# A change to a kernel

A Trainium2 kernel in raw Bass. Each change is traced through the code before it is run; then its result is given, and at the end why.

## The inputs

From the reference program:

~~~python
kernel_name = 'mk_hybrid_d1_jaxref_r8_99d317'
~~~

The reference program's inputs, by name, type and shape:

~~~text
L0_attn_a_x: float32 [16, 512, 128]
L0_attn_a_qkv_w: float32 [128, 384]
L0_attn_a_qkv_b: float32 [384]
L0_attn_a_out_w: float32 [128, 128]
L0_attn_a_out_b: float32 [128]
L0_attn_b_W_in: float32 [512, 128]
L0_attn_b_W_x: float32 [40, 256]
L0_attn_b_W_dt: float32 [256, 8]
L0_attn_b_b_dt: float32 [256]
L0_attn_b_A_log: float32 [256, 16]
L0_attn_b_W_bc: float32 [32, 256]
L0_attn_b_W_zy: float32 [256, 256]
L0_attn_b_W_mix: float32 [256, 256]
L0_attn_b_D: float32 [256]
L0_attn_b_ln_gamma: float32 [256]
L0_attn_b_ln_beta: float32 [256]
L0_attn_b_W_out: float32 [128, 256]
L0_ffn_router_w: float32 [8, 128]
L0_ffn_gate_w: float32 [8, 128, 256]
L0_ffn_gate_b: float32 [8, 256]
L0_ffn_up_w: float32 [8, 128, 256]
L0_ffn_up_b: float32 [8, 256]
L0_ffn_down_w: float32 [8, 256, 128]
L0_ffn_down_b: float32 [8, 128]
~~~

## The kernel

This version passes the check below. Parts that the changes do not touch are left out, as marked.

~~~python
from contextlib import ExitStack
import numpy as np
import concourse.bass as bass
from concourse import mybir
P = 128
F32 = mybir.dt.float32
BF16 = mybir.dt.bfloat16
U32 = mybir.dt.uint32
ALU = mybir.AluOpType
ACT = mybir.ActivationFunctionType
AX = mybir.AxisListType.X
B, T, DM = 16, 512, 128
TB = T // P
NH, HD = 16, 8
HG = 4
SCALE = HD ** -0.5
PARTS = 3
SLOTS = PARTS * PARTS
QR = SLOTS * HD
BIAS = 96
K_SLOTS = ((5, 7), (1, 8), (2, 4))
QUAD = 4
NE, DF = 8, 256
FB = DF // P
DI, NS, DR = 256, 16, 8
DB = DI // P
GC = 32
NK = P // GC
NCB = DI // GC
NM = NS // NK
NG = NM * NCB
NP = NG // 2
QP = NP // NM
PROD = 8
ITERS, STEP, EPS = 8, 0.99, 1e-5
TH = T // 2
HB = TH // P
RING = (0, 1, 2, 4)
NHID = 4
PE_Z, PE_X, PE_V, PE_BC, PE_U, PE_D, PE_C = 3, 5, 7, 10, 11, 12, 15
DVE_VAR, DVE_NORM, DVE_Y, DVE_BC, DVE_BCN, DVE_DU = 3, 4, 7, 9, 10, 11
FIRST_C = 4
AHEAD = 2
MAX_AT = 3
PE_START, ACT_START = (1, 2, 3), (4, 7)
DVE_START = ((1,), (2,), (3,), (4, 5), (6,), (7,), (8,), (9,))
BATCH = 2
NB = NP // BATCH
LAG = 3
SUM_AT = (3, 6, 8, 11, 14)
LATE_AT = (1, 2, 2)
class Place:
    def __init__(self, seq, section, turn=0):
        self.seq, self.section, self.turn = seq, section, turn
class Signal:
    def __init__(self, sem, before, turn, behind, unit=1):
        self.sem, self.n, self.unit = sem, (before, turn, behind), unit
        self.seen = [0, 0, 0]
        self.total = before + ITERS * turn + behind
    def up(self, at):
        self.seen[at.section] += 1
        return self.unit
    def count(self, at, k):
        before, turn, _ = self.n
        skipped = (0, before, before + ITERS * turn)[at.section]
        value = at.seq * (self.total * self.unit) + (skipped + k) * self.unit
        return value + at.turn * (turn * self.unit) if at.section == 1 else value
    def last(self, at):
        return self.count(at, self.seen[at.section])
def hybrid_kernel(nc, t, out):
    with ExitStack() as ctx:
        sems = []
        def sb(name, shape, dt=F32):
            return ctx.enter_context(nc.sbuf_tensor(name, shape, dt))
        def signal(name, before=0, turn=0, behind=0, unit=1):
            s = Signal(ctx.enter_context(nc.semaphore(name)), before, turn, behind, unit)
            sems.append((name, s))
            return s
        ps = ctx.enter_context(nc.psum_tensor("ps", [P, 8, 512], F32))
        WEIGHTS = {
# ... lines 81 to 113 left out
        def piece(n):
            at, used[0] = used[0], used[0] + n
            assert used[0] <= NG * T
            return region[:, at:at + n]
# ... lines 118 to 125 left out
        def ring(at, n):
            return work[:, at * T:(at + n) * T].rearrange("p (k t) -> p k t", t=T)
# ... lines 128 to 152 left out
        hid = ring(2, 4).rearrange("p (e f) t -> p e f t", f=FB)
        acc = work[:, 6 * T:7 * T].rearrange("p (b c) -> p b c", b=TB)
        xT = ring(0, DB)
        yT = sb("yT", [P, DB, T + 1])
        x_mixed = sb("x_mixed", [P, TB, DI])
        skip_u = sb("skip_u", [P, 2, HB, DI])
        x_bc = sb("x_bc", [P, TB, 2 * NS])
        dtlow = sb("dtlow", [DR + 1, T])
        cT = dtlow[0:NE]
        delta = sb("delta", [P, TB, DI])
        sp = [scr[:, 1024 * k:1024 * (k + 1)] for k in range(4)]
        bcq = sb("bcq", [P, HB, 2, NS])
        bcn = sb("bcn", [P, 2, HB, 2, NS])
# ... lines 166 to 177 left out
        loaded = ctx.enter_context(nc.semaphore("loaded"))
        prepared = ctx.enter_context(nc.semaphore("prepared"))
        prep_a = ctx.enter_context(nc.semaphore("prep_a"))
        prepared_v = ctx.enter_context(nc.semaphore("prepared_v"))
        x_loaded = signal("x_loaded", 1, unit=16)
        x_free = signal("x_free", 1)
        experts_loaded = ctx.enter_context(nc.semaphore("experts_loaded"))
        out_ready = signal("out_ready", behind=1)
        stored = signal("stored", behind=1, unit=16)
        vchain = signal("vchain", 50, 12, 20)
        class Norm:
            def __init__(self, name, *n):
                self.var = signal(name + "_var", *n)
                self.std = signal(name + "_std", *n)
                self.xn = signal(name + "_xn", *(TB * k for k in n))
                self.turned = signal(name + "_turned", *n)
                self.xnT = signal(name + "_xnT", *n)
# ... lines 195 to 251 left out
        y_ready = signal("y_ready", 1, 2, 2)
        front = (2, 2, 0)
        bc_done = signal("bc_done", *front)
        ss_done = signal("ss_done", *front)
        nrm_done = signal("nrm_done", *front)
        bc_normed = signal("bc_normed", *front)
        u_done = signal("u_done", *front)
        du_done = signal("du_done", *front)
        skip_done = signal("skip_done", *front)
        c_rep = signal("c_rep", *front)
        c_copied = signal("c_copied", *front)
        filled = signal("filled", NM + 1, 2 * NM, NM - 1)
        scan = (1, 2, 1)
        b_done = signal("b_done", *(NP * n for n in scan))
        scanned = signal("scanned", *(NP * n for n in scan))
# ... lines 267 to 283 left out
        bank = lambda n: ps[:, n, :]
# ... lines 285 to 289 left out
        half6 = ps[:, 6, :].rearrange("p (b c) -> p b c", b=HB)
# ... lines 291 to 299 left out
        def _(eng):
# ... lines 301 to 308 left out
            for dst, name in ((gate_w, "gate_w"), (up_w, "up_w"), (down_w, "down_w")):
                eng.dma_start(dst[:], t[name]).then_inc(experts_loaded, 16)
            def keep_ends(at, ks):
                for p in range(NP):
                    eng.wait_ge(scanned.sem, scanned.count(at, NP * ks + p + 1))
                    eng.dma_start(
                        hend[:, 2 * p:2 * p + 2],
                        hst[:, p % NHID, :].rearrange("p (s t) -> p s t", s=2)[:, :, TH - 1],
                        allow_slow_non_contiguous=True).then_inc(ended[p % NHID].sem, ended[p % NHID].up(at))
            def loop_ends(b):
                keep_ends(Place(b, 0), 0)
                with eng.Fori(0, ITERS) as i:
                    keep_ends(Place(b, 1, i), 1)
# ... lines 322 to 341 left out
        def _(eng):
# ... lines 343 to 444 left out
            def mixture(at, coming=None):
                turn_norm(at, n_moe, blocks(4))
                eng.wait_ge(experts_loaded, 16 * 3)
                eng.wait_ge(n_moe.xnT.sem, n_moe.xnT.count(at, 1))
                for tb in range(TB):
                    mm = eng.matmul(ps[:, 5, tb * NE:(tb + 1) * NE], xnT[:, tb * P:(tb + 1) * P],
                                    w["router"][:], start=(tb == 0), stop=(tb == TB - 1))
                mm.then_inc(routed.sem, routed.up(at))
                def into(u):
                    e, f = divmod(u, FB)
                    if u >= 2:
                        eng.wait_ge(silued.sem, silued.count(at, u - 1))
                    mm = eng.matmul(bank(u % 2), gate_w[:, e, f * P:(f + 1) * P], xnT[:],
                                    start=True, stop=True)
                    mm.then_inc(gated.sem, gated.up(at))
                    if u >= 2:
                        eng.wait_ge(hidden.sem, hidden.count(at, u - 1))
                    mm = eng.matmul(bank(2 + u % 2), up_w[:, e, f * P:(f + 1) * P], xnT[:],
                                    start=True, stop=True)
                    mm.then_inc(upped.sem, upped.up(at))
                def down(e):
                    eng.wait_ge(hidden.sem, hidden.count(at, FB * (e + 1)))
                    if e >= 2:
                        eng.wait_ge(summed.sem, summed.count(at, e - 1))
                    for tb in range(TB):
                        for f in range(FB):
                            mm = eng.matmul(blocks(6 + e % 2)[:, tb, :],
                                            hid[:, e % 2, f, tb * P:(tb + 1) * P],
                                            down_w[:, e, f, :], start=(tb == 0 and f == 0),
                                            stop=(tb == TB - 1 and f == FB - 1))
                    mm.then_inc(downed.sem, downed.up(at))
                for u in range(4):
                    into(u)
                eng.wait_ge(r_comb.sem, r_comb.count(at, 1))
                for tb in range(TB):
                    mm = eng.transpose(ps[0:NE, 5, tb * P:(tb + 1) * P], rt[:, 7, tb, :], ident[:])
                mm.then_inc(c_turned.sem, c_turned.up(at))
                eng.wait_ge(comb_copied.sem, comb_copied.count(at, 1))
                for tb in range(TB):
                    mm = eng.matmul(blocks(4)[:, tb, :], cT[:, tb * P:(tb + 1) * P], down_b[:],
                                    start=(tb == 0), stop=(tb == TB - 1))
                mm.then_inc(biased.sem, biased.up(at))
                for e in range(NE):
                    down(e)
                    if e < NE - 2:
                        into(2 * e + 4)
                        into(2 * e + 5)
                    if coming is not None and e in PE_START:
                        start(coming, PE_START.index(e))
# ... lines 494 to 541 left out
            def tokens(hf, tb, shift=1):
                at = (hf * HB + tb) * P + shift
                return slice(at, at + P)
            def front_x(at, hf, kf):
                if at.section or kf:
                    eng.wait_ge(c_copied.sem, c_copied.count(at, kf))
                for tb in range(HB):
                    eng.matmul(ps[:, 7, tb * 32:(tb + 1) * 32], ident[:], x_bc[:, hf * HB + tb, :],
                               start=(tb == 0), stop=False)
                for tb in range(HB):
                    eng.matmul(half6[:, tb, :], ident[:], x_mixed[:, hf * HB + tb, :],
                               start=(tb == 0), stop=False)
            def front_bc(at, hf, kf):
                eng.wait_ge(y_ready.sem, y_ready.count(at, kf + 1 if at.section else 1))
                for tb in range(HB):
                    for h in range(DB):
                        mm = eng.matmul(ps[:, 7, tb * 32:(tb + 1) * 32], yT[:, h, tokens(hf, tb, 0)],
                                        w["w_bc"][:, h, :], start=False,
                                        stop=(tb == HB - 1 and h == DB - 1))
                mm.then_inc(bc_done.sem, bc_done.up(at))
            def front_u(at, hf, kf):
                for tb in range(HB):
                    for h in range(DB):
                        mm = eng.matmul(half6[:, tb, :], yT[:, h, tokens(hf, tb)], mix_y[:, h, :],
                                        start=False, stop=(tb == HB - 1 and h == DB - 1))
                mm.then_inc(u_done.sem, u_done.up(at))
            def front_c(at, hf, kf):
                eng.wait_ge(bc_normed.sem, bc_normed.count(at, kf + 1))
                eng.wait_ge(skip_done.sem, skip_done.count(at, kf + 1))
                for m in range(NM):
                    for tb in range(HB):
                        c = m % 2 * TH + tb * P
                        for k in range(NK):
                            n = NK * m + k
                            mm = eng.matmul(
                                ps[GC * k:GC * (k + 1), 6 + m // 2, c:c + P],
                                bcn[:, hf, tb, 1, n:n + 1].broadcast_to([P, GC]), ident[:],
                                start=(m % 2 == 0 and tb == 0), stop=(m % 2 == 1 and tb == HB - 1))
                mm.then_inc(c_rep.sem, c_rep.up(at))
            def back_d(at, hf):
                for tb in range(HB):
                    eng.matmul(half5[:, tb, :], ident[:], skip_u[:, hf, tb, :],
                               start=(tb == 0), stop=False)
            def back_z(at, hf, kb):
                eng.wait_ge(ysc_copied.sem, ysc_copied.count(at, kb + 1))
                for tb in range(HB):
                    for h in range(DB):
                        mm = eng.matmul(half5[:, tb, h * P:(h + 1) * P],
                                        yscT[:, h, tb * P:(tb + 1) * P], ident[:], start=False,
                                        stop=(tb == HB - 1 and h == DB - 1))
                mm.then_inc(z_done.sem, z_done.up(at))
            def back_v(at, hf, kb):
                eng.wait_ge(v_done.sem, v_done.count(at, kb + 1))
                for h in range(DB):
                    for tb in range(HB):
                        mm = eng.transpose(ps[:, 5, h * TH + tb * P:h * TH + (tb + 1) * P],
                                           vn[:, tb, h * P:(h + 1) * P], ident[:])
                mm.then_inc(vt_done.sem, vt_done.up(at))
            def sum_states(at, ks, j):
                eng.wait_ge(prod_done.sem, prod_done.count(at, NP * ks + BATCH * (j + 1)))
                for q in range(4):
                    p = BATCH * j + q // 2
                    mm = eng.matmul(ps[GC * q:GC * (q + 1), 3, j % 2 * TH:(j % 2 + 1) * TH],
                                    w["sel"][:], prod[:, p % PROD, q % 2 * TH:(q % 2 + 1) * TH],
                                    start=(j == 0), stop=(j == NB - 1))
                mm.then_inc(nsummed.sem, nsummed.up(at))
# ... lines 608 to 616 left out
            def scan_unit(at, hf, ks, kb, kf):
                other = 1 - hf
                follows = kb is not None
                for p in range(NP):
                    if p % QP == 0:
                        eng.wait_ge(filled.sem, filled.count(at, NM * ks + p // QP + (0 if follows else 1)))
                    if p >= 4 or follows:
                        eng.wait_ge(scanned.sem, scanned.count(at, NP * ks + p - 3))
                    scan_input(at, p)
                    if follows:
                        for k in range(LAG):
                            if p == LATE_AT[k]:
                                sum_states(at, ks - 1, NB - LAG + k)
                    if p == PE_Z and follows:
                        back_z(at, other, kb)
                    if p == PE_X and kf is not None:
                        front_x(at, other, kf)
                    if p in SUM_AT:
                        sum_states(at, ks, SUM_AT.index(p))
                    if p == PE_V and follows:
                        back_v(at, other, kb)
                    if p == PE_BC and kf is not None:
                        front_bc(at, other, kf)
                    if p == PE_U and kf is not None:
                        front_u(at, other, kf)
                    if p == PE_D:
                        if kf is None:
                            eng.wait_ge(y_ready.sem, y_ready.count(at, 1))
                            for e in range(DB):
                                gate_y(0, e)
                        back_d(at, hf)
                    if kf is None and p == PE_D - 2:
                        gate_x()
                    if p == PE_C and kf is not None:
                        front_c(at, other, kf)
                if kf is None:
                    for j in range(NB - LAG, NB):
                        sum_states(at, ks, j)
            def gate_y(hf, e):
                for h in range(DB):
                    mm = eng.matmul(ps[:, 6 + e, hf * TH:(hf + 1) * TH],
                                    w["w_zy"][:, h, e * P:(e + 1) * P],
                                    yT[:, h, hf * TH:(hf + 1) * TH],
                                    start=False, stop=(hf == 1 and h == DB - 1))
                return mm
            def gate_x():
                for e in range(DB):
                    eng.matmul(bank(6 + e), w["w_in"][:, DI + e * P:DI + (e + 1) * P], xnT[:],
                               start=True, stop=False)
            def ssm_output(at):
                eng.wait_ge(y_ready.sem, y_ready.count(at, 2))
                for e in range(DB):
                    gate_y(1, e).then_inc(z2_done.sem, z2_done.up(at))
                for h in range(DB):
                    eng.wait_ge(gy_done.sem, gy_done.count(at, h + 1))
                    for tb in range(TB):
                        mm = eng.matmul(blocks(2)[:, tb, :], gy[:, h, tb * P:(tb + 1) * P],
                                        w["w_out"][:, h, :], start=(tb == 0 and h == 0),
                                        stop=(tb == TB - 1 and h == DB - 1))
                mm.then_inc(o2_done.sem, o2_done.up(at))
# ... lines 677 to 680 left out
            with eng.Fori(0, B) as b:
# ... lines 682 to 686 left out
                with eng.Fori(0, ITERS) as i:
                    turn = Place(b, 1, i)
                    scan_unit(turn, 1, 0, 0, 0)
                    scan_unit(turn, 0, 1, 1, 1)
                at = Place(b, 2)
                scan_unit(at, 1, 0, 0, None)
                back_z(at, 1, 1)
                back_v(at, 1, 1)
                ssm_output(at)
                mixture(at, Place(b + 1, 0))
        @block.scalar
        def _(eng):
            def root(at, n):
                eng.wait_ge(n.var.sem, n.var.count(at, 1))
                eng.activation(std[:], meanvar[:, :, 1], ACT.Sqrt, bias=eps[:]
                    ).then_inc(n.std.sem, n.std.up(at))
            def copy_turned(at, n, dst, src):
                eng.wait_ge(n.turned.sem, n.turned.count(at, 1))
                eng.activation(dst, src, ACT.Copy).then_inc(n.xnT.sem, n.xnT.up(at))
            def start(at, step):
                if step == 0:
# ... lines 708 to 710 left out
                if step >= 2:
# ... lines 712 to 714 left out
                    eng.activation(qk_slots[:, 0, :, s + 1:s + 3, :],
                                   qk_slots[:, 0, :, s:s + 1, :].broadcast_to([P, TB * NH, 2, HD]),
                                   ACT.Copy).then_inc(repeated_a.sem, repeated_a.up(at))
            def attention(at):
                def copy_head(h):
                    eng.wait_ge(qk_turned.sem, qk_turned.count(at, h + 1))
                    if h == 0:
                        eng.wait_ge(heads_zero.sem, heads_zero.count(at, 1))
                    if h >= QUAD:
                        eng.wait_ge(rescored.sem, rescored.count(at, TB * (h - QUAD + 1)))
                    eng.activation(heads[0:QR, h % QUAD], turned, ACT.Copy
                                   ).then_inc(qk_copied.sem, qk_copied.up(at))
                def copy_max(h):
                    eng.wait_ge(max_turned.sem, max_turned.count(at, h + 1))
                    eng.activation(heads[BIAS:BIAS + 2, h % QUAD, 0], ps[BIAS:BIAS + 2, 6, :],
                                   ACT.Copy).then_inc(max_copied.sem, max_copied.up(at))
                def exp(h, kb):
                    eng.wait_ge(rescored.sem, rescored.count(at, TB * h + kb + 1))
                    if h >= HG and h % HG == 0:
                        eng.wait_ge(weighed.sem, weighed.count(at, h - HG + kb + 1))
                    eng.activation(probsT[:, h % HG, kb, :], bank(3 + (TB * h + kb) % 2), ACT.Exp,
                                   scale=SCALE).then_inc(exped.sem, exped.up(at))
                def copy_out(c):
                    eng.wait_ge(weighed.sem, weighed.count(at, TB * (c + 1)))
                    eng.activation(oT, bank(7), ACT.Copy).then_inc(o_copied.sem, o_copied.up(at))
                copy_head(0)
                copy_head(1)
                for h in range(NH + AHEAD + 2):
                    behind = h - AHEAD
                    for b in range(TB):
                        if b == MAX_AT and 1 <= h <= NH and h % 2 == 0:
                            copy_max(h - 1)
                        if 0 <= behind < NH:
                            exp(behind, b)
                    if behind >= HG and behind % HG == 0:
                        copy_out(behind // HG - 1)
                    if h + 2 < NH:
                        copy_head(h + 2)
                eng.wait_ge(a_turned.sem, a_turned.count(at, 1))
                eng.activation(attnT, bank(7), ACT.Copy).then_inc(a_copied.sem, a_copied.up(at))
            def mixture(at, coming=None):
                root(at, n_moe)
                copy_turned(at, n_moe, xnT[:], bank(4))
                eng.wait_ge(r_shift.sem, r_shift.count(at, 1))
                eng.activation(rt[:, 1], rt[:, 0], ACT.Exp).then_inc(r_exp.sem, r_exp.up(at))
                def silu(u):
                    e, f = divmod(u, FB)
                    eng.wait_ge(gated.sem, gated.count(at, u + 1))
                    if u >= 2:
                        eng.wait_ge(hidden.sem, hidden.count(at, u - 1))
                    eng.activation(gs[:, u % 2, :], bank(u % 2), ACT.Silu,
                                                 bias=w["gate_b"][:, e, f:f + 1]
                                                     ).then_inc(silued.sem, silued.up(at))
                for u in range(4):
                    silu(u)
                eng.wait_ge(c_turned.sem, c_turned.count(at, 1))
                eng.activation(cT, ps[0:NE, 5, :], ACT.Copy
                    ).then_inc(comb_copied.sem, comb_copied.up(at))
                for u in range(4, NE * FB):
                    silu(u)
                    if coming is not None and u in ACT_START:
                        start(coming, ACT_START.index(u))
                if coming is not None:
                    for step in range(len(ACT_START), 2 + PARTS):
                        start(coming, step)
            def ssm_inputs(at):
                root(at, n_ssm)
                copy_turned(at, n_ssm, xnT[:], bank(4))
                for h in range(DB):
                    eng.wait_ge(xT_done.sem, xT_done.count(at, h + 1))
                    eng.activation(xT[:, h, :], bank(5 + h), ACT.Copy
                        ).then_inc(xT_copied.sem, xT_copied.up(at))
                eng.wait_ge(dt_done.sem, dt_done.count(at, 1))
                eng.activation(dtlow[0:DR, :], ps[0:DR, 4, :], ACT.Copy
                    ).then_inc(dt_copied.sem, dt_copied.up(at))
                eng.wait_ge(dl_done.sem, dl_done.count(at, 1))
                eng.activation(sp[1], ps[:, 5:7, :].rearrange("p h t -> p (h t)"), ACT.Abs
                               ).then_inc(dl_abs.sem, dl_abs.up(at))
                eng.wait_ge(dl_abs.sem, dl_abs.count(at, 1))
                eng.activation(sp[1], sp[1], ACT.Exp, scale=-1.0).then_inc(dl_exp.sem, dl_exp.up(at))
                eng.wait_ge(dl_exp.sem, dl_exp.count(at, 1))
                eng.activation(sp[3], sp[1], ACT.Ln, bias=one[:]).then_inc(dl_ln.sem, dl_ln.up(at))
                eng.wait_ge(xmix_done.sem, xmix_done.count(at, 1))
                eng.activation(x_bc[:].rearrange("p b c -> p (b c)"), ps[:, 7, 0:P], ACT.Copy)
                eng.activation(x_mixed[:].rearrange("p b c -> p (b c)"),
                               ps[:, 0:2, :].rearrange("p k c -> p (k c)"), ACT.Copy
                               ).then_inc(x_mixed_a.sem, x_mixed_a.up(at))
                front_root(at, 0, 0)
                for cb in range(NCB):
                    eng.wait_ge(dl_rep.sem, dl_rep.count(at, cb + 1))
                    for m in range(NM):
                        g = NCB * m + cb
                        ins = eng.activation(da[:, :, g, :], bank(RING[cb % 4]).rearrange(
                            "p (f t) -> p f t", f=2), ACT.Exp,
                                             scale=decay[:, g:g + 1])
                    ins.then_inc(da_ready.sem, da_ready.up(at))
                    if cb == FIRST_C + 1:
                        front_c(at, 0, 0)
            def front_root(at, hf, kf):
                eng.wait_ge(ss_done.sem, ss_done.count(at, kf + 1))
                eng.activation(nrm[:], ss[:], ACT.Sqrt).then_inc(nrm_done.sem, nrm_done.up(at))
            def front_c(at, hf, kf):
                eng.wait_ge(c_rep.sem, c_rep.count(at, kf + 1))
                eng.activation(crep[:, hf].rearrange("p m t -> p (m t)"),
                               ps[:, 6:8, :].rearrange("p k c -> p (k c)"), ACT.Copy
                               ).then_inc(c_copied.sem, c_copied.up(at))
            def fill(at, hf, m, tb):
                for k in range(NK):
                    n = NK * m + k
                    ins = eng.activation(
                        scan_in[:, m, tb, :, k, :], du[:, hf, tb, :].rearrange("p (e c) -> p e c", c=GC),
                        ACT.Copy, scale=bcn[:, hf, tb, 0, n:n + 1])
                return ins
            def front_fill(at, hf, ks, kf):
                eng.wait_ge(du_done.sem, du_done.count(at, kf + 1))
                eng.wait_ge(bc_normed.sem, bc_normed.count(at, kf + 1))
                eng.wait_ge(b_done.sem, b_done.count(at, NP * ks + QP))
                fill(at, hf, 0, 0)
                fill(at, hf, 0, 1).then_inc(filled.sem, filled.up(at))
                front_c(at, hf, kf)
            def back_sum(at, hf, kb):
                eng.wait_ge(nsummed.sem, nsummed.count(at, LAG + NB * kb))
                eng.activation(yscT[:].rearrange("p h t -> p (h t)"), bank(3),
                                                 ACT.Copy).then_inc(ysc_copied.sem, ysc_copied.up(at))
            def back_keep(at, hf, kb):
                for h in range(DB):
# ... lines 841 to 843 left out
            def back_root(at, hf, kb):
                eng.wait_ge(zvar.sem, zvar.count(at, kb + 1))
                eng.activation(std[:, 0:HB], meanvar[:, 0:HB, 1], ACT.Sqrt, bias=eps[:]
                    ).then_inc(zstd.sem, zstd.up(at))
            def back_v(at, hf, kb):
                eng.wait_ge(znmr.sem, znmr.count(at, kb + 1))
                for tb in range(HB):
                    ins = eng.activation(vn[:, tb, :], half5[:, tb, :], ACT.Identity,
                                         bias=nmr[:, tb:tb + 1], scale=rstd[:, tb:tb + 1])
                ins.then_inc(v_done.sem, v_done.up(at))
            def back_last(at, hf, kb):
                eng.wait_ge(vt_done.sem, vt_done.count(at, kb + 1))
                for h in range(DB):
                    ins = eng.activation(yT[:, h, hf * TH + 1:(hf + 1) * TH + 1],
                                         ps[:, 5, h * TH:(h + 1) * TH], ACT.Identity,
                                         bias=w["beta"][:, h:h + 1], scale=w["gamma"][:, h:h + 1])
                ins.then_inc(y_ready.sem, y_ready.up(at))
            def scan_unit(at, hf, ks, kb, kf):
                other = 1 - hf
                eng.wait_ge(b_done.sem, b_done.count(at, NP * (ks - 1) + 2 * QP))
                fill(at, hf, 1, 0)
                back_sum(at, other, kb)
                fill(at, hf, 1, 1).then_inc(filled.sem, filled.up(at))
                if kf is not None:
                    back_keep(at, other, kb)
                back_root(at, other, kb)
                eng.wait_ge(b_done.sem, b_done.count(at, NP * (ks - 1) + 3 * QP))
                fill(at, hf, 2, 0)
                back_v(at, other, kb)
                fill(at, hf, 2, 1).then_inc(filled.sem, filled.up(at))
                eng.wait_ge(b_done.sem, b_done.count(at, NP * (ks - 1) + 4 * QP))
                fill(at, hf, 3, 0)
                if kf is not None:
                    front_root(at, other, kf)
                fill(at, hf, 3, 1).then_inc(filled.sem, filled.up(at))
                if kf is not None:
                    front_fill(at, other, ks, kf)
                else:
                    back_last(at, other, kb)
            def ssm_output(at):
                for e in range(DB):
                    eng.wait_ge(z2_done.sem, z2_done.count(at, e + 1))
                    eng.activation(gz[:, e, :], bank(6 + e), ACT.Silu
                                   ).then_inc(z2_silu.sem, z2_silu.up(at))
# ... lines 888 to 890 left out
            begin_with(start, 2 + PARTS)
            with eng.Fori(0, B) as b:
                at = Place(b, 0)
                attention(at)
                mixture(at)
                ssm_inputs(at)
                front_root(at, 1, 1)
                front_fill(at, 1, 0, 1)
                with eng.Fori(0, ITERS) as i:
                    turn = Place(b, 1, i)
                    scan_unit(turn, 1, 0, 0, 0)
                    scan_unit(turn, 0, 1, 1, 1)
                at = Place(b, 2)
                scan_unit(at, 1, 0, 0, None)
# ... lines 905 to 911 left out
        def _(eng):
            def hold(eng):
                holds.append(len(holds))
                eng.memset(held[:, holds[-1]:holds[-1] + 1], 0.0)
            holds = []
            def moments(at, src, done, nb=TB, vchain=vchain):
                for tb in range(nb):
                    ins = eng.bn_stats(stats[:, tb, :], src[:, tb, :])
                ins.then_inc(vchain.sem, vchain.up(at))
                eng.wait_ge(vchain.sem, vchain.last(at))
                hold(eng)
                for tb in range(nb):
                    ins = eng.bn_aggr(meanvar[:, tb, :], stats[:, tb, :])
                ins.then_inc(done.sem, done.up(at))
            def norm(at, n, src):
                moments(at, src, n.var)
                scale(at, n, src, vchain)
# ... lines 929 to 1009 left out
            def attention(at):
# ... lines 1011 to 1048 left out
                eng.tensor_tensor(x_res[:], blocks(6), x_res[:], ALU.add
                    ).then_inc(x1_ready.sem, x1_ready.up(at))
            def mixture(at, dst, ready, coming=None):
                norm(at, n_moe, x_res)
                eng.wait_ge(routed.sem, routed.count(at, 1))
# ... lines 1054 to 1139 left out
                if ready is not None:
                    eng.memset(rs[:, 0], 0.0).then_inc(ready.sem, ready.up(at))
            def ssm_inputs(at):
                norm(at, n_ssm, x_res)
                eng.memset(yT[:], 0.0).then_inc(y_ready.sem, y_ready.up(at))
                eng.wait_ge(dl_abs.sem, dl_abs.count(at, 1))
                eng.tensor_scalar(sp[0], ps[:, 5:7, :].rearrange("p h t -> p (h t)"), 0.0, None, ALU.max
                                  ).then_inc(dl_relu.sem, dl_relu.up(at))
                eng.wait_ge(dl_exp.sem, dl_exp.count(at, 1))
                eng.tensor_scalar(sp[2], sp[1], 1.0, None, ALU.add)
                flat = delta[:].rearrange("p b c -> p (b c)")
                eng.tensor_scalar(flat, sp[1], -0.5, 1.0, ALU.mult, ALU.add
                                  ).then_inc(vchain.sem, vchain.up(at))
                eng.wait_ge(vchain.sem, vchain.last(at))
                eng.scalar_tensor_tensor(out=sp[2], in0=sp[2], scalar=-1.0, in1=sp[1],
                                         op0=ALU.add, op1=ALU.subtract
                                             ).then_inc(vchain.sem, vchain.up(at))
                eng.wait_ge(vchain.sem, vchain.last(at))
                eng.tensor_tensor(sp[2], sp[2], flat, ALU.mult).then_inc(vchain.sem, vchain.up(at))
                eng.wait_ge(vchain.sem, vchain.last(at))
                eng.tensor_tensor(sp[2], sp[0], sp[2], ALU.subtract).then_inc(vchain.sem, vchain.up(at))
                eng.wait_ge(vchain.sem, vchain.last(at))
                eng.wait_ge(dl_ln.sem, dl_ln.count(at, 1))
                eng.tensor_tensor(flat, sp[2], sp[3], ALU.add).then_inc(dl_ready.sem, dl_ready.up(at))
                eng.wait_ge(dl_ready.sem, dl_ready.count(at, 1))
                front_bc(at, 0, 0)
                front_norm(at, 0, 0)
                front_du(at, 0, 0)
                eng.wait_ge(bc_normed.sem, bc_normed.count(at, 1))
                eng.wait_ge(du_done.sem, du_done.count(at, 1))
                for m in range(NM):
                    for tb in range(HB):
                        ins = eng.tensor_tensor(
                            scan_in[:, m, tb],
                            du[:, 0, tb, :].rearrange("p (e o c) -> p e o c", o=1, c=GC
                                                      ).broadcast_to([P, NCB, NK, GC]),
                            bcn[:, 0, tb, 0, NK * m:NK * (m + 1)].rearrange(
                                "p (o k u) -> p o k u", o=1, u=1).broadcast_to([P, NCB, NK, GC]),
                            ALU.mult)
                    ins.then_inc(filled.sem, filled.up(at))
            def cut_decay(at):
                eng.wait_ge(da_ready.sem, da_ready.count(at, NCB))
                eng.memset(da[:, 0, :, 0], 0.0).then_inc(da_cut.sem, da_cut.up(at))
                eng.wait_ge(da_cut.sem, da_cut.count(at, 1))
            def front_bc(at, hf, kf):
                eng.wait_ge(bc_done.sem, bc_done.count(at, kf + 1))
                both = ps[:, 7, 0:HB * 2 * NS]
                flat = bcq[:].rearrange("p b k n -> p (b k n)")
                eng.tensor_copy(flat, both).then_inc(vchain.sem, vchain.up(at))
                eng.wait_ge(vchain.sem, vchain.last(at))
                eng.tensor_tensor(flat, both, flat, ALU.mult).then_inc(vchain.sem, vchain.up(at))
                eng.wait_ge(vchain.sem, vchain.last(at))
                eng.tensor_reduce(ss[:], bcq[:].rearrange("p b k n -> p (b k) n"),
                                                 AX, ALU.add).then_inc(ss_done.sem, ss_done.up(at))
            def front_norm(at, hf, kf):
                eng.wait_ge(nrm_done.sem, nrm_done.count(at, kf + 1))
                eng.tensor_scalar(rn[:], nrm[:], EPS, None, ALU.max).then_inc(vchain.sem, vchain.up(at))
                eng.wait_ge(vchain.sem, vchain.last(at))
                eng.reciprocal(rn[:], rn[:]).then_inc(vchain.sem, vchain.up(at))
                eng.wait_ge(vchain.sem, vchain.last(at))
                eng.tensor_tensor(
                    bcn[:, hf].rearrange("p b k n -> p (b k) n"),
                    ps[:, 7, 0:HB * 2 * NS].rearrange("p (v n) -> p v n", n=NS),
                    rn[:].rearrange("p (v o) -> p v o", o=1).broadcast_to([P, HB * 2, NS]), ALU.mult
                        ).then_inc(bc_normed.sem, bc_normed.up(at))
            def front_du(at, hf, kf):
                eng.wait_ge(u_done.sem, u_done.count(at, kf + 1))
                eng.tensor_tensor(du[:, hf], half6, delta[:, hf * HB:(hf + 1) * HB, :],
                                                 ALU.mult).then_inc(du_done.sem, du_done.up(at))
                eng.tensor_tensor(
                    skip_u[:, hf], half6,
                    w["skip"][:].rearrange("p (o c) -> p o c", o=1).broadcast_to([P, HB, DI]),
                    ALU.mult).then_inc(skip_done.sem, skip_done.up(at))
            def back_var(at, hf, kb):
                eng.wait_ge(z_done.sem, z_done.count(at, kb + 1))
                moments(at, half5, zvar, HB)
            def back_norm(at, hf, kb):
                eng.wait_ge(zstd.sem, zstd.count(at, kb + 1))
                eng.reciprocal(rstd[:, 0:HB], std[:, 0:HB]).then_inc(vchain.sem, vchain.up(at))
                eng.wait_ge(vchain.sem, vchain.last(at))
                eng.scalar_tensor_tensor(
                    out=nmr[:, 0:HB], in0=meanvar[:, 0:HB, 0], scalar=-1.0, in1=rstd[:, 0:HB],
                    op0=ALU.mult, op1=ALU.mult).then_inc(znmr.sem, znmr.up(at))
            def back_y(at, hf, kb):
                eng.wait_ge(vt_done.sem, vt_done.count(at, kb + 1))
                eng.wait_ge(ytmp_done.sem, ytmp_done.count(at, kb + 1))
                for h in range(DB):
                    ins = eng.scalar_tensor_tensor(
                        out=yT[:, h, hf * TH + 1:(hf + 1) * TH + 1], in0=ps[:, 5, h * TH:(h + 1) * TH],
                        scalar=gamma_s[:, h:h + 1], in1=ytmp[:, h, :], op0=ALU.mult, op1=ALU.add)
                ins.then_inc(y_ready.sem, y_ready.up(at))
            def scan_unit(at, hf, ks, kb, kf):
                other = 1 - hf
                follows = kb is not None
                for p in range(NP):
                    eng.wait_ge(b_done.sem, b_done.count(at, NP * ks + p + 1))
                    if p >= NHID or follows:
                        eng.wait_ge(prod_done.sem, prod_done.count(at, NP * ks + p - NHID + 1))
                    end = ended[p % NHID]
                    if hf == 0:
                        if p >= NHID:
                            eng.wait_ge(end.sem, end.count(at, p // NHID))
                        eng.tensor_tensor_scan(
                            hst[:, p % NHID, :],
                            da[:, 0, 2 * p:2 * p + 2, :].rearrange("p s t -> p (s t)"),
                            bank(RING[p % 4]), 0.0, ALU.mult, ALU.add
                            ).then_inc(scanned.sem, scanned.up(at))
                    else:
                        if p < NHID:
                            eng.wait_ge(end.sem, end.count(at, 0))
                        for s in range(2):
                            half = slice(s * TH, (s + 1) * TH)
                            ins = eng.tensor_tensor_scan(
                                hst[:, p % NHID, half], da[:, 1, 2 * p + s, :],
                                ps[:, RING[p % 4], half], hend[:, 2 * p + s:2 * p + s + 1],
                                ALU.mult, ALU.add)
                        ins.then_inc(scanned.sem, scanned.up(at))
                    if follows:
                        if p == DVE_VAR:
                            back_var(at, other, kb)
                        if p == DVE_NORM:
                            back_norm(at, other, kb)
                        if p == DVE_Y and kf is not None:
                            back_y(at, other, kb)
                    if kf is not None:
                        if p == DVE_BC:
                            front_bc(at, other, kf)
                        if p == DVE_BCN:
                            front_norm(at, other, kf)
                        if p == DVE_DU:
                            front_du(at, other, kf)
            def ssm_output(at):
                for e in range(DB):
                    eng.wait_ge(z2_silu.sem, z2_silu.count(at, e + 1))
                    eng.tensor_tensor(gy[:, e, :], gz[:, e, :], yT[:, e, 1:T + 1], ALU.mult
                                      ).then_inc(gy_done.sem, gy_done.up(at))
                eng.wait_ge(o2_done.sem, o2_done.count(at, 1))
                eng.tensor_tensor(x_res[:], blocks(2), x_res[:], ALU.add
                    ).then_inc(x3_ready.sem, x3_ready.up(at))
                eng.wait_ge(x3_ready.sem, x3_ready.count(at, 1))
# ... lines 1280 to 1312 left out
                back_var(at, 1, 1)
                back_norm(at, 1, 1)
                ssm_output(at)
                mixture(at, x_out, out_ready, Place(b + 1, 0))
        @block.gpsimd
        def _(eng):
            def scan_unit(at, hf, ks, ready, follows):
                if not follows:
                    eng.wait_ge(stored.sem, stored.count(at, 1))
                    eng.wait_ge(da_cut.sem, da_cut.count(at, 1))
                for p in range(NP):
                    eng.wait_ge(scanned.sem, scanned.count(at, NP * ks + p + 1))
                    if p == 0:
                        eng.wait_ge(c_copied.sem, c_copied.count(at, ready))
                    if p % BATCH == 0 and (p >= PROD or follows):
                        eng.wait_ge(nsummed.sem, nsummed.count(
                            at, NB * ks + (p - PROD) // BATCH + 1 + (LAG if follows else 0)))
                    eng.tensor_tensor(
                        prod[:, p % PROD, :].rearrange("p (s t) -> p s t", s=2),
                        hst[:, p % NHID, :].rearrange("p (s t) -> p s t", s=2),
                        crep[:, hf, p // QP, :].rearrange("p (o t) -> p o t", o=1).broadcast_to([P, 2, TH]),
                        ALU.mult).then_inc(prod_done.sem, prod_done.up(at))
            eng.wait_ge(loaded, 16 * n_loads)
            with eng.Fori(0, B) as b:
                at = Place(b, 0)
                scan_unit(at, 0, 0, 1, False)
                with eng.Fori(0, ITERS) as i:
                    turn = Place(b, 1, i)
                    scan_unit(turn, 1, 0, 0, True)
                    scan_unit(turn, 0, 1, 1, True)
                scan_unit(Place(b, 2), 1, 0, 0, True)
        for name, s in sems:
            assert tuple(s.seen) == tuple(s.n), (name, s.seen, s.n)
def _rows(a):
    return np.ascontiguousarray(a.reshape(-1, P, a.shape[-1]).transpose(1, 0, 2))
def kernel(**inputs):
    import concourse.bacc as bacc
# ... lines 1350 to 1357 left out
    sel = np.tile(np.eye(GC, dtype=np.float32), (NK, 1))
# ... lines 1359 to 1379 left out
    for name, v in arrays.items():
        v = np.ascontiguousarray(v)
        in_map["in_" + name] = v
        tensors[name] = nc.dram_tensor("in_" + name, v.shape, F32, kind="ExternalInput").ap()
    out = nc.dram_tensor("out", (B, T, DM), F32, kind="ExternalOutput").ap()
# ... lines 1385 to 1388 left out
~~~

## The check

Each version is built for the chip and then run in the instruction-level simulator with its race detector on. The run must end, and the outputs must be finite and agree with the reference within bounds. A version can fail by a data race, a semaphore race, a deadlock, NaN or inf, wrong values, a read of memory that it has not written, or a refusal by the build. The simulator fills memory that was never written with NaN and refuses most reads of bytes that still belong to an earlier tile. The race detector takes semaphore waits and drains, with what follows from them, as order. Queue order serves between TensorE's matmuls and transposes, except in the row-tile case below; on another engine it does not order a compute instruction's write after an earlier compute instruction's read, whatever the distance. It also counts as data races, when nothing orders them, two engines on one PSUM bank and 32-partition quadrant, reads included; two matmuls from different row tiles of one tiling mode into one bank and quadrant; and two Pool instructions in which different Q7 cores both read or both write the same 16 partitions, the cores being counted from each operand's start partition. A wait on an engine's compute instruction covers its earlier compute instructions. Most reads of SBUF or PSUM bytes last written under another tensor's name are refused, padding included.

## Change 1, to the kernel above

~~~diff
--- before.py
+++ after.py
@@ -37,8 +37,9 @@
 HB = TH // P
 RING = (0, 1, 2, 4)
 NHID = 4
-PE_Z, PE_X, PE_V, PE_BC, PE_U, PE_D, PE_C = 3, 5, 7, 10, 11, 12, 15
-DVE_VAR, DVE_NORM, DVE_Y, DVE_BC, DVE_BCN, DVE_DU = 3, 4, 7, 9, 10, 11
+PE_Z, PE_X, PE_V, PE_BC, PE_U, PE_C = 3, 5, 7, 8, 10, 15
+DVE_VAR, DVE_NORM, DVE_Y, DVE_BC, DVE_BCN, DVE_DU = 3, 4, 6, 8, 9, 10
+POOL_SKIP = 15
 FIRST_C = 4
 AHEAD = 2
 MAX_AT = 3
@@ -47,8 +48,8 @@
 BATCH = 2
 NB = NP // BATCH
 LAG = 3
-SUM_AT = (3, 6, 8, 11, 14)
-LATE_AT = (1, 2, 2)
+SUM_AT = (6, 7, 7, 11, 13)
+LATE_AT = (1, 2, 3)
 class Place:
     def __init__(self, seq, section, turn=0):
         self.seq, self.section, self.turn = seq, section, turn
@@ -156,6 +157,7 @@
         yT = sb("yT", [P, DB, T + 1])
         x_mixed = sb("x_mixed", [P, TB, DI])
         skip_u = sb("skip_u", [P, 2, HB, DI])
+        u_sb = sb("u_sb", [P, HB, DI])
         x_bc = sb("x_bc", [P, TB, 2 * NS])
         dtlow = sb("dtlow", [DR + 1, T])
         cT = dtlow[0:NE]
@@ -184,7 +186,7 @@
         experts_loaded = ctx.enter_context(nc.semaphore("experts_loaded"))
         out_ready = signal("out_ready", behind=1)
         stored = signal("stored", behind=1, unit=16)
-        vchain = signal("vchain", 50, 12, 20)
+        vchain = signal("vchain", 46, 8, 20)
         class Norm:
             def __init__(self, name, *n):
                 self.var = signal(name + "_var", *n)
@@ -257,6 +259,8 @@
         bc_normed = signal("bc_normed", *front)
         u_done = signal("u_done", *front)
         du_done = signal("du_done", *front)
+        sq_done = signal("sq_done", *front)
+        u_copied = signal("u_copied", *front)
         skip_done = signal("skip_done", *front)
         c_rep = signal("c_rep", *front)
         c_copied = signal("c_copied", *front)
@@ -567,7 +571,8 @@
                 mm.then_inc(u_done.sem, u_done.up(at))
             def front_c(at, hf, kf):
                 eng.wait_ge(bc_normed.sem, bc_normed.count(at, kf + 1))
-                eng.wait_ge(skip_done.sem, skip_done.count(at, kf + 1))
+                eng.wait_ge(du_done.sem, du_done.count(at, kf + 1))
+                eng.wait_ge(u_copied.sem, u_copied.count(at, kf + 1))
                 for m in range(NM):
                     for tb in range(HB):
                         c = m % 2 * TH + tb * P
@@ -578,7 +583,8 @@
                                 bcn[:, hf, tb, 1, n:n + 1].broadcast_to([P, GC]), ident[:],
                                 start=(m % 2 == 0 and tb == 0), stop=(m % 2 == 1 and tb == HB - 1))
                 mm.then_inc(c_rep.sem, c_rep.up(at))
-            def back_d(at, hf):
+            def back_d(at, hf, kb):
+                eng.wait_ge(skip_done.sem, skip_done.count(at, kb - 1))
                 for tb in range(HB):
                     eng.matmul(half5[:, tb, :], ident[:], skip_u[:, hf, tb, :],
                                start=(tb == 0), stop=False)
@@ -628,25 +634,25 @@
                             if p == LATE_AT[k]:
                                 sum_states(at, ks - 1, NB - LAG + k)
                     if p == PE_Z and follows:
+                        back_d(at, other, kb)
                         back_z(at, other, kb)
                     if p == PE_X and kf is not None:
                         front_x(at, other, kf)
-                    if p in SUM_AT:
-                        sum_states(at, ks, SUM_AT.index(p))
                     if p == PE_V and follows:
                         back_v(at, other, kb)
+                    for j in range(NB - LAG):
+                        if p == SUM_AT[j]:
+                            sum_states(at, ks, j)
                     if p == PE_BC and kf is not None:
                         front_bc(at, other, kf)
                     if p == PE_U and kf is not None:
                         front_u(at, other, kf)
-                    if p == PE_D:
-                        if kf is None:
-                            eng.wait_ge(y_ready.sem, y_ready.count(at, 1))
-                            for e in range(DB):
-                                gate_y(0, e)
-                        back_d(at, hf)
-                    if kf is None and p == PE_D - 2:
+                    if kf is None and p == 10:
                         gate_x()
+                    if kf is None and p == 12:
+                        eng.wait_ge(y_ready.sem, y_ready.count(at, 1))
+                        for e in range(DB):
+                            gate_y(0, e)
                     if p == PE_C and kf is not None:
                         front_c(at, other, kf)
                 if kf is None:
@@ -690,6 +696,7 @@
                     scan_unit(turn, 0, 1, 1, 1)
                 at = Place(b, 2)
                 scan_unit(at, 1, 0, 0, None)
+                back_d(at, 1, 1)
                 back_z(at, 1, 1)
                 back_v(at, 1, 1)
                 ssm_output(at)
@@ -799,7 +806,9 @@
                 eng.activation(x_mixed[:].rearrange("p b c -> p (b c)"),
                                ps[:, 0:2, :].rearrange("p k c -> p (k c)"), ACT.Copy
                                ).then_inc(x_mixed_a.sem, x_mixed_a.up(at))
+                front_square(at, 0, 0)
                 front_root(at, 0, 0)
+                front_keep(at, 0, 0)
                 for cb in range(NCB):
                     eng.wait_ge(dl_rep.sem, dl_rep.count(at, cb + 1))
                     for m in range(NM):
@@ -810,6 +819,13 @@
                     ins.then_inc(da_ready.sem, da_ready.up(at))
                     if cb == FIRST_C + 1:
                         front_c(at, 0, 0)
+            def front_square(at, hf, kf):
+                eng.wait_ge(bc_done.sem, bc_done.count(at, kf + 1))
+                eng.activation(bcq[:].rearrange("p b k n -> p (b k n)"), ps[:, 7, 0:HB * 2 * NS],
+                               ACT.Square).then_inc(sq_done.sem, sq_done.up(at))
+            def front_keep(at, hf, kf):
+                eng.wait_ge(du_done.sem, du_done.count(at, kf + 1))
+                eng.activation(u_sb[:], half6, ACT.Copy).then_inc(u_copied.sem, u_copied.up(at))
             def front_root(at, hf, kf):
                 eng.wait_ge(ss_done.sem, ss_done.count(at, kf + 1))
                 eng.activation(nrm[:], ss[:], ACT.Sqrt).then_inc(nrm_done.sem, nrm_done.up(at))
@@ -874,9 +890,11 @@
                 eng.wait_ge(b_done.sem, b_done.count(at, NP * (ks - 1) + 4 * QP))
                 fill(at, hf, 3, 0)
                 if kf is not None:
+                    front_square(at, other, kf)
                     front_root(at, other, kf)
                 fill(at, hf, 3, 1).then_inc(filled.sem, filled.up(at))
                 if kf is not None:
+                    front_keep(at, other, kf)
                     front_fill(at, other, ks, kf)
                 else:
                     back_last(at, other, kb)
@@ -894,7 +912,9 @@
                 attention(at)
                 mixture(at)
                 ssm_inputs(at)
+                front_square(at, 1, 1)
                 front_root(at, 1, 1)
+                front_keep(at, 1, 1)
                 front_fill(at, 1, 0, 1)
                 with eng.Fori(0, ITERS) as i:
                     turn = Place(b, 1, i)
@@ -1182,13 +1202,7 @@
                 eng.memset(da[:, 0, :, 0], 0.0).then_inc(da_cut.sem, da_cut.up(at))
                 eng.wait_ge(da_cut.sem, da_cut.count(at, 1))
             def front_bc(at, hf, kf):
-                eng.wait_ge(bc_done.sem, bc_done.count(at, kf + 1))
-                both = ps[:, 7, 0:HB * 2 * NS]
-                flat = bcq[:].rearrange("p b k n -> p (b k n)")
-                eng.tensor_copy(flat, both).then_inc(vchain.sem, vchain.up(at))
-                eng.wait_ge(vchain.sem, vchain.last(at))
-                eng.tensor_tensor(flat, both, flat, ALU.mult).then_inc(vchain.sem, vchain.up(at))
-                eng.wait_ge(vchain.sem, vchain.last(at))
+                eng.wait_ge(sq_done.sem, sq_done.count(at, kf + 1))
                 eng.tensor_reduce(ss[:], bcq[:].rearrange("p b k n -> p (b k) n"),
                                                  AX, ALU.add).then_inc(ss_done.sem, ss_done.up(at))
             def front_norm(at, hf, kf):
@@ -1206,10 +1220,6 @@
                 eng.wait_ge(u_done.sem, u_done.count(at, kf + 1))
                 eng.tensor_tensor(du[:, hf], half6, delta[:, hf * HB:(hf + 1) * HB, :],
                                                  ALU.mult).then_inc(du_done.sem, du_done.up(at))
-                eng.tensor_tensor(
-                    skip_u[:, hf], half6,
-                    w["skip"][:].rearrange("p (o c) -> p o c", o=1).broadcast_to([P, HB, DI]),
-                    ALU.mult).then_inc(skip_done.sem, skip_done.up(at))
             def back_var(at, hf, kb):
                 eng.wait_ge(z_done.sem, z_done.count(at, kb + 1))
                 moments(at, half5, zvar, HB)
@@ -1316,7 +1326,13 @@
                 mixture(at, x_out, out_ready, Place(b + 1, 0))
         @block.gpsimd
         def _(eng):
-            def scan_unit(at, hf, ks, ready, follows):
+            def skip(at, hf, kf):
+                eng.wait_ge(u_copied.sem, u_copied.count(at, kf + 1))
+                eng.tensor_tensor(
+                    skip_u[:, hf], u_sb[:],
+                    w["skip"][:].rearrange("p (o c) -> p o c", o=1).broadcast_to([P, HB, DI]),
+                    ALU.mult).then_inc(skip_done.sem, skip_done.up(at))
+            def scan_unit(at, hf, ks, ready, follows, kf):
                 if not follows:
                     eng.wait_ge(stored.sem, stored.count(at, 1))
                     eng.wait_ge(da_cut.sem, da_cut.count(at, 1))
@@ -1332,15 +1348,18 @@
                         hst[:, p % NHID, :].rearrange("p (s t) -> p s t", s=2),
                         crep[:, hf, p // QP, :].rearrange("p (o t) -> p o t", o=1).broadcast_to([P, 2, TH]),
                         ALU.mult).then_inc(prod_done.sem, prod_done.up(at))
+                    if p == POOL_SKIP and kf is not None:
+                        skip(at, 1 - hf, kf)
             eng.wait_ge(loaded, 16 * n_loads)
             with eng.Fori(0, B) as b:
                 at = Place(b, 0)
-                scan_unit(at, 0, 0, 1, False)
+                skip(at, 0, 0)
+                scan_unit(at, 0, 0, 1, False, 1)
                 with eng.Fori(0, ITERS) as i:
                     turn = Place(b, 1, i)
-                    scan_unit(turn, 1, 0, 0, True)
-                    scan_unit(turn, 0, 1, 1, True)
-                scan_unit(Place(b, 2), 1, 0, 0, True)
+                    scan_unit(turn, 1, 0, 0, True, 0)
+                    scan_unit(turn, 0, 1, 1, True, 1)
+                scan_unit(Place(b, 2), 1, 0, 0, True, None)
         for name, s in sems:
             assert tuple(s.seen) == tuple(s.n), (name, s.seen, s.n)
 def _rows(a):
~~~

### Trace

1. The hunks in order.
- Constants: `PE_D` goes; `PE_BC` 10→8, `PE_U` 11→10; `DVE_Y, DVE_BC, DVE_BCN, DVE_DU` become 6, 8, 9, 10; `POOL_SKIP = 15`; `SUM_AT = (6, 7, 7, 11, 13)`; `LATE_AT = (1, 2, 3)`.
- New SBUF `u_sb` [128, 2, 256] fp32, 2 KiB per partition.
- `vchain` 50, 12, 20 → 46, 8, 20.
- New signals `sq_done`, `u_copied`, both (2, 2, 0).
- PE `front_c` (banks 6, 7) waits on `du_done` and `u_copied` instead of `skip_done`.
- PE `back_d` (bank 5) takes `kb` and waits on `skip_done.count(at, kb - 1)`.
- PE `scan_unit`: `back_d(at, other, kb)` moves to p = 3 before `back_z`; sums after `back_v`; `gate_x` at 10, `gate_y` at 12.
- PE tail: `back_d(at, 1, 1)`.
- ACT: `front_square` (bank 7 → `bcq`), `front_keep` (bank 6 → `u_sb`), called in `ssm_inputs`, `scan_unit` and the main body.
- DVE: `front_bc` keeps only the reduce; `front_du` loses the `skip_u` product.
- Pool: `skip` writes `skip_u[:, hf]` from `u_sb`, once before the first scan and at p = 15.

2. Sizes and counts. NK = 4, NCB = 8, NM = 4, NG = 32, NP = 16, QP = 4, NB = 8, HB = 2. `front_bc` loses two `vchain` increments and runs twice before the loop and twice per turn: 50−4 = 46, 12−4 = 8. `sq_done`, `u_copied` and `skip_done` each get two increments in section 0 and two per turn, none behind. The final assert holds on the printed lines. The SBUF total cannot be formed; growth is 2 KiB. Pool's `skip` reads only SBUF, and all operands start at partition 0.

3. `skip_done` as `back_d` counts it. `total` = 2 + 8·2 = 18. For b = 0, Pool increments in this order:
- 1: `skip(at, 0, 0)`, `skip_u[:, 0]`
- 2: section 0, p = 15, `skip_u[:, 1]`
- 3: turn 0 first unit, `skip_u[:, 0]`
- 4: turn 0 second unit, `skip_u[:, 1]`

In section 1, `count(at, kb - 1)` = 2 + kb − 1 + 2i. Turn 0, first unit (kb = 0, other = 0) gives 1 and reads `skip_u[:, 0]`, written by increment 1. The second unit (kb = 1, other = 1) gives 2 and reads `skip_u[:, 1]`, increment 2. Turn 3 first unit gives 7, half 0, from turn 2's first unit. In section 2, `count(at, -1)` = 17 (half 0) and `count(at, 0)` = 18 (half 1). Each wait meets the write it needs.

4. Does Pool overwrite `skip_u[:, other]` before PE has read it? PE reads at p = 3 and Pool writes at p = 15 after waiting on `u_copied`. That follows `du_done`, which follows `u_done` from PE p = 10, and it covers the earlier matmul. The wait chain closes this.

5. `u_sb`, read by Pool and rewritten by ACT. The single buffer is written by `front_keep` and read by `skip`. Is the next `front_keep` ordered after the previous `skip`?

Section 0: Pool's `skip(at, 0, 0)` precedes its products. Those products give `prod_done`, on which PE `sum_states(at, 0, 0)` waits at p = 6. PE then does `front_u` at p = 10 (if section 0 passes kf = 1, as Pool's call does), then `u_done`, `du_done`, `front_keep(at, 1, 1)`. A wait on a later Pool product covers the earlier `skip`.

Loop: the `skip` at p = 15 of unit U precedes unit U+1's products. PE's sum at p = 6 of U+1 waits on `prod_done` for two of them, before `front_u`. The `back_d` wait alone is one behind, but this chain suffices.

6. Bank 6 readers. DVE `front_du` reads `half6`, then ACT `front_keep` waits on `du_done`. PE `front_c` waits on both. The three engines are in sequence.

7. Bank 7. PE `front_bc` → `bc_done` → ACT Square → `sq_done` → DVE reduce → `ss_done` → Sqrt → `nrm_done` → DVE `front_norm` reads bank 7. The next Square overwrites `bcq` after ACT's earlier wait on `ss_done`. In `ssm_inputs`, the ACT copy of `ps[:, 7, 0:P]` carries `x_mixed_a` on the next instruction; the PE lines that wait on it are left out.

8. Bank 5, `back_d` moved. It now writes `half5` with `start=True` at p = 3 of unit U+1. The previous readers are DVE `back_y` at p = 6 of unit U and, behind the loop, ACT `back_last`. In unit U PE waited on `y_ready` in `front_bc`, which covers `back_y`. For the tail `back_d(at, 1, 1)`, PE waited on `y_ready.count(at, 1)` at p = 12, which is `back_last`. Bank 5 is free in both cases.

9. Bank 3 sums. The last late sum (j = 7) is now at p = 3, issued before `back_d` and `back_z` at the same p. ACT `back_sum` waits on `nsummed.count(at, LAG + NB * kb)`, and `back_z` waits on `ysc_copied`. The new group's j = 0 at p = 6 comes after that wait, so `start=(j == 0)` does not clear bank 3 under the copy. At p = 3 PE waits on `scanned` for the previous unit's last scan and `prod_done` for its 16 products. Pool's p = 15 product precedes `skip`, so this holds.

10. Is there a cycle through the new DVE positions? Take turn 0, first unit. PE at p ≥ 4 waits on `scanned.count(NP*ks + p - 3)`: `scan_input(p)` needs scan p−4 done. DVE scan p needs `b_done` p+1.
- DVE p = 6: `back_y` waits on `vt_done`, given by PE p = 7. PE p = 7 needs scan 3 and `v_done`.
- `v_done` needs `znmr` from DVE p = 4 and ACT's wait `b_done.count(NP*(ks-1) + 3*QP)`, from the previous unit. This passes.
- PE p = 7 sums j = 1, 2 wait on products up to 6, that is p = 5. Scan 5 precedes `back_y`. Pool's p = 4 waits on `nsummed` 0 + (−2) + 1 + 3 = 2, a late sum. Satisfied.
- PE p = 8 waits on `filled.count(NM*ks + 2)`, which is ACT's `fill(hf, 2, 1)`, after `back_v`. Then `front_bc` waits on `y_ready`, met by DVE p = 6.
- DVE p = 8 waits on `sq_done`. ACT reaches `front_square` after a `b_done` wait on the previous unit and `bc_done`. Met.
- DVE p = 10 needs `u_done` from PE p = 10, which needs scan 6.
- PE p = 11, j = 3 needs products up to p = 7. Pool p = 6 waits on `nsummed` 3. PE p = 13, j = 4 needs product 9; Pool p = 8 waits on 4 (j = 0, p = 6).
- Pool p = 14 waits on 3 + 1 + 3 = 7, which is j = 3, done at PE p = 11. Pool p = 12 needs j = 2.
- Pool's `skip` needs `u_copied`; ACT `front_keep` needs only `du_done`. Pool's next unit at p = 0 waits on `nsummed` of −4 + 1 + 3 = 0 relative, that is j = 4 of the previous unit.

No cycle appears.

11. Section 0. Pool's first `skip` waits on ACT `front_keep(at, 0, 0)`, which needs DVE `front_du(at, 0, 0)`, which needs `u_done`. The PE `ssm_inputs` lines are left out. ACT's `front_keep` now sits before the `dl_rep` loop; `u_done` must precede PE's `dl_rep` work or be independent of `da_ready`, and that order is not printed. DVE needed `nrm_done` from the same spot before `front_du`. For b ≥ 1, `front_keep(at, 0, 0)` follows many PE waits on later products, so it is ordered after the last `skip`.

12. Pool neighbours. `skip` and the product touch different buffers, with operands from partition 0, so each core keeps its 16 partitions. Consecutive writes of one `skip_u` half are separated by PE's read chain of step 4.

13. Behind the loop, `gate_x` at p = 10 writes banks 6 and 7. The last ACT `front_c` copy precedes ACT's `filled` increments, which PE waits on at p = 4 and 8 of that unit.

14. Forecast. No fault was found on the printed lines. The riskiest new access is ACT's rewrite of the single `u_sb` against Pool's earlier read. It is closed by `sum_states`' wait on `prod_done` ahead of `front_u`. The unseen PE order in `ssm_inputs` and the SBUF margin remain open. The version should pass.

Verdict before the run: it passes the check (chance of passing: 72 in 100).

### Result

The version passed the check. It also gave the right result on a Trainium2 chip.

## Why change 1 passed

A near version failed with a data race:

~~~text
PsumBankConflict: PSUM bank conflict (core 0): DVE READ(ps) and the earlier Activation READ(ps) both use PSUM bank 6, partitions 0-31, and nothing orders them: the earlier instruction is Activation instruction #132 and engine DVE is only synchronized with Activation instructions through #131.
Prior Instruction I-3410 : ACT Activation wait:S[u_done]>=R[Activation_tmp_3403] out=[dt.float32@u_sb_set:[[512, 128], [1, 512]]] in=[dt.float32@ps_set+3072:[[4096, 128], [1, 512]], 0, 1, 0] func=ActivationFunctionType.Copy  update:S[u_copied]++1
[cut]
~~~

From that version to this one:

~~~diff
--- before.py
+++ after.py
@@ -38,7 +38,7 @@
 RING = (0, 1, 2, 4)
 NHID = 4
-PE_Z, PE_X, PE_V, PE_BC, PE_U, PE_C = 3, 6, 6, 8, 9, 15
-DVE_VAR, DVE_NORM, DVE_Y, DVE_BC, DVE_BCN, DVE_DU = 3, 4, 6, 8, 9, 9
-POOL_SKIP = 9
+PE_Z, PE_X, PE_V, PE_BC, PE_U, PE_C = 3, 5, 7, 8, 10, 15
+DVE_VAR, DVE_NORM, DVE_Y, DVE_BC, DVE_BCN, DVE_DU = 3, 4, 6, 8, 9, 10
+POOL_SKIP = 15
 FIRST_C = 4
 AHEAD = 2
@@ -48,7 +48,7 @@
 BATCH = 2
 NB = NP // BATCH
-LAG = 2
-SUM_AT = (3, 6, 7, 10, 13, 15)
-LATE_AT = (0, 3)
+LAG = 3
+SUM_AT = (6, 7, 7, 11, 13)
+LATE_AT = (1, 2, 3)
 class Place:
     def __init__(self, seq, section, turn=0):
@@ -637,10 +637,11 @@
                         back_d(at, other, kb)
                         back_z(at, other, kb)
-                    if p in SUM_AT[:-1]:
-                        sum_states(at, ks, SUM_AT.index(p))
                     if p == PE_X and kf is not None:
                         front_x(at, other, kf)
                     if p == PE_V and follows:
                         back_v(at, other, kb)
+                    for j in range(NB - LAG):
+                        if p == SUM_AT[j]:
+                            sum_states(at, ks, j)
                     if p == PE_BC and kf is not None:
                         front_bc(at, other, kf)
@@ -655,6 +656,4 @@
                     if p == PE_C and kf is not None:
                         front_c(at, other, kf)
-                    if p == SUM_AT[-1]:
-                        sum_states(at, ks, len(SUM_AT) - 1)
                 if kf is None:
                     for j in range(NB - LAG, NB):
@@ -826,5 +825,5 @@
                                ACT.Square).then_inc(sq_done.sem, sq_done.up(at))
             def front_keep(at, hf, kf):
-                eng.wait_ge(u_done.sem, u_done.count(at, kf + 1))
+                eng.wait_ge(du_done.sem, du_done.count(at, kf + 1))
                 eng.activation(u_sb[:], half6, ACT.Copy).then_inc(u_copied.sem, u_copied.up(at))
             def front_root(at, hf, kf):
~~~

The easiest place to break was PSUM bank 6. Before the change, only VectorE read `half6` after `u_done`, twice in `front_du`. The change adds a ScalarE reader, `eng.activation(u_sb[:], half6, ACT.Copy)`.

The check counts two engines on one bank and quadrant as a race, reads included. The Trainium skill, "PSUM — Partial Sum Buffer", agrees: a ScalarE read overlapping a VectorE read there was measured to raise a collision error and return wrong data.

The line that keeps it right is `eng.wait_ge(du_done.sem, du_done.count(at, kf + 1))` in `front_keep`. `du_done` rides on the VectorE product that reads `half6`, so the copy starts after that read completes. TensorE's `front_c` then waits on `du_done` and `u_copied` before rewriting the bank.

The near version waited on `u_done` there, which orders the copy only after the matmuls. Its message shows this: I-3410 has `wait:S[u_done]`, writes `u_sb_set`, reads `ps_set+3072` (6 × 512, bank 6) and updates `u_copied`. The message is cut before the VectorE instruction. It is likely the `du[:, hf]` product, which waits on the same `u_done` count and on nothing from ScalarE's copy. This version with only that wait reverted was not run.

The trace in hindsight. Step 6 decided it by ordering `front_keep` behind `du_done`, without stating that two readers collide. Step 14 ranked `u_sb` as the riskiest access; the near run failed on bank 6. The counts of steps 2, 3 and 10 recompute (46, 8; 1, 2, 7, 17, 18; `nsummed` 2, 3, 4, 6, 7, 0). Step 8 skipped the first `back_d` of turn 0, where no `back_y` precedes and the earlier readers of bank 5 are in `ssm_inputs`. Steps 5, 7 and 11 rested on left-out TensorE lines, step 5 on a guessed kf = 1. The pass settles those orders, that skipped case and the SBUF margin.

To carry over. When a change gives a PSUM bank and quadrant a reader on a second engine, check that one reader is ordered after the other reader's completion, not only after the matmul's, and that the next writer is ordered after both.
